# A change to a kernel

A Trainium2 kernel in raw Bass. Each change is traced through the code before it is run; then its result is given, and at the end why.

## The inputs

From the reference program:

~~~python
kernel_name = 'mk_audio_tower_d1_tok_audfeat768_r4_5dee88'
~~~

The reference program's inputs, by name, type and shape:

~~~text
x: float32 [64, 90, 250]
L0_tok_W: float32 [192, 1440]
L0_tok_b: float32 [192]
L0_attn_W_qkv: float32 [192, 576]
L0_attn_b_qkv: float32 [576]
L0_ffn_norm_scale: float32 [192]
L0_ffn_gate_w: float32 [16, 192]
L0_ffn_gate_b: float32 [16]
L0_ffn_mlp1_w: float32 [16, 768, 192]
L0_ffn_mlp1_b: float32 [16, 768]
L0_ffn_mlp2_w: float32 [16, 192, 384]
L0_ffn_mlp2_b: float32 [16, 192]
~~~

## The kernel

This version passes the check below. Parts that the changes do not touch are left out, as marked.

~~~python
from contextlib import ExitStack
import concourse.bass as bass
from concourse import mybir
F32 = mybir.dt.float32
F16 = mybir.dt.float16
I32 = mybir.dt.int32
U32 = mybir.dt.uint32
ALU = mybir.AluOpType
ACT = mybir.ActivationFunctionType
AX = mybir.AxisListType
CLIPS, CHANNELS, PATCH, SEQ = 64, 90, 16, 15
TOKENS = CLIPS * SEQ
TILES = 8
TT = TOKENS // TILES
FEAT = CHANNELS * PATCH
FC = 12
FK = FEAT // FC
H = 192
HC = 2
HK = H // HC
E, K, I = 16, 4, 384
IC = I // 128
SLOTS = 128
SLOT_BITS = 7
MT = TOKENS * K // SLOTS + E - 1
PAIRS = TILES * K
AHEAD = 2
EPS = 1e-5
LIMIT, ALPHA = 7.0, 1.702
SCALE = 1.0 / float(H) ** 0.5
OFF_CLIP = -1.0e30
ROW = H + E
W1E = HC * 2 * I
W2E = IC * H
RING = 3
GATHERS = 4
GROUP = 4
SETTLED = 12
HELD = 4
FIRST = (0, 2, 6, FC)
EARLY = TILES - 2
POOL_EVERY = 3
def audio_tower_kernel(nc, x, tok_w, tok_b, qkv_w, qk_b, v_b, norm_scale, gate_w, gate_b,
                       w1, b1, w2, b2, out):
    ctx = ExitStack()
    with ctx:
        def sb(name, shape, dt=F32):
            return ctx.enter_context(nc.sbuf_tensor(name, shape, dt))
        def sem(name):
            return ctx.enter_context(nc.semaphore(name))
        t_rows = nc.dram_tensor("t_rows", (TOKENS, ROW), F32).ap()
        w1_sb = sb("w1_sb", [128, E * W1E])
        w2_sb = sb("w2_sb", [128, E * W2E])
        tokw = sb("tokw", [128, FC * H])
        tokw_sb = tokw[0:FK, :].rearrange("p (c n) -> p c n", c=FC)
        qkvw = sb("qkvw", [128, HC * (3 * H + 2)])
        qkvw_sb = qkvw[0:HK, :].rearrange("p (c n) -> p c n", c=HC)
        gatew_sb = sb("gatew_sb", [HK, HC, E])
        b2_sb = sb("b2_sb", [E, H])
        tokb_sb = sb("tokb_sb", [TT, H])
        vb_sb = sb("vb_sb", [TT, H])
        qkb_sb = sb("qkb_sb", [HK, 4])
        nscale_sb = sb("nscale_sb", [TT, H])
        gateb_sb = sb("gateb_sb", [TT, E])
        ident = sb("ident", [128, 128])
        clip_mask = sb("clip_mask", [TT, TT])
        before = sb("before", [TT, SLOTS], F16)
        ones = sb("ones", [TT, SLOTS], F16)
        iota_e = sb("iota_e", [TT, E])
        iota_s = sb("iota_s", [TT, SLOTS], F16)
        token_id = sb("token_id", [TT, TILES])
        pad_row = sb("pad_row", [SLOTS, 2])
        lower = sb("lower", [E, TILES, E], F16)
        eps_sb = sb("eps_sb", [TT, 1])
        minus_half = sb("minus_half", [TT, 1])
        uc = sb("uc", [TT, 2, H])
        x_sb = sb("x_sb", [FK, RING * FC * TT])
        h = sb("h", [TT, TILES, H])
        hn_all = sb("hn_all", [128, TILES * H])
        hn = hn_all[0:TT, :].rearrange("p (i n) -> p i n", i=TILES)
        ln2_all = sb("ln2_all", [128, TILES * H])
        ln2 = ln2_all[0:TT, :].rearrange("p (i n) -> p i n", i=TILES)
        bn = sb("bn", [TT, TILES, 6])
        mv = sb("mv", [TT, TILES, 2])
        mv2 = sb("mv2", [TT, TILES, 2])
        var_eps = sb("var_eps", [TT, TILES])
        rstd = sb("rstd", [TT, TILES])
        var2 = sb("var2", [TT, TILES, 2])
        rstd2 = sb("rstd2", [TT, TILES, 2])
        hT = sb("hT", [HK, 2, HC, TT])
        tT = sb("tT", [HK, 2, HC, TT])
        key_all = sb("key_all", [128, 2 * HC * TT])
        key = key_all[0:HK, :].rearrange("p (b m t) -> p b m t", b=2, m=HC)
        fold = sb("fold", [HK, HC, H])
        fold_k = sb("fold_k", [HK, HC])
        fold_q = qkvw_sb[:, :, 3 * H + 1]
        fold_1 = sb("fold_1", [TT, 1])
        int_sb = key_all[:, 0:3 * 160].bitcast(I32).rearrange("p (a n) -> p a n", a=3)
        v = sb("v", [TT, 2, H + 1])
        sm = sb("sm", [TT, TT])
        nmax = sb("nmax", [TT, TILES])
        prob = sb("prob", [TT, TT])
        psums = sb("psums", [TT, TILES])
        rsum = sb("rsum", [TT, TILES])
        probT = sb("probT", [TT, TT])
        logits = sb("logits", [TT, TILES, E])
        top = sb("top", [TT, TILES, 8])
        topi = sb("topi", [TT, TILES, 8], U32)
        topif = sb("topif", [TT, TILES, K])
        nh = TILES * K * E
        hot = tokw[0:TT, 0:nh].rearrange("p (i k e) -> p i k e", i=TILES, k=K)
        prod = tokw[0:TT, nh:2 * nh].rearrange("p (i k e) -> p i k e", i=TILES, k=K)
        hot3 = tokw[0:TT, 0:nh].rearrange("p (c e) -> p c e", e=E)
        prod3 = tokw[0:TT, nh:2 * nh].rearrange("p (c e) -> p c e", e=E)
        mask = sb("mask", [TT, TILES, E], F16)
        dv = sb("dv", [TT, TILES, K])
        ev = sb("ev", [TT, TILES, K])
        es = sb("es", [TT, TILES])
        route = sb("route", [TT, TILES, K])
        comb = sb("comb", [TT, TILES, E])
        comb_prod = qkvw[0:TT, 0:K * TILES * E].rearrange("p (k i e) -> p k i e", k=K, i=TILES)
        combT = sb("combT", [E, TILES, TT])
        cnt_i = tokw[0:E, 2 * nh:2 * nh + 2 * TT].bitcast(I32).rearrange("p (a t) -> p a t", a=2)
        cnt_t = sb("cnt_t", [E, TT], F16)
        cnt_c = sb("cnt_c", [E, 1])
        upto = sb("upto", [E, E], F16)
        iota_c = sb("iota_c", [E, MT])
        ended = sb("ended", [E, MT], F16)
        o = K * TILES * E
        pos_i = qkvw[0:TT, o:o + 3 * PAIRS].bitcast(I32).rearrange("p (a c) -> p a c", a=3)
        pos_lo = qkvw[0:TT, o + 3 * PAIRS:o + 4 * PAIRS]
        pos_hi = qkvw[0:TT, o + 4 * PAIRS:o + 5 * PAIRS].bitcast(F16)[:, 0:PAIRS]
        owner = sb("owner", [1, -(-MT // GROUP) * GROUP], I32)
        pad_now = sb("pad_now", [SLOTS, MT])
        get_row = sb("get_row", [SLOTS, MT], U32)
        put_row = sb("put_row", [SLOTS, MT], U32)
        xg = [hn_all[:, c * ROW:(c + 1) * ROW] for c in range(GATHERS)]
        ysb = [hn_all[:, GATHERS * ROW + c * H:GATHERS * ROW + (c + 1) * H] for c in range(RING)]
        weight = sb("weight", [SLOTS, GATHERS])
        xT = sb("xT", [HK + 1, 2, HC, SLOTS])
        glu, lin, sig, gs = (ln2_all[:, n * I:(n + 1) * I] for n in range(4))
        aT = tokw[:, 2 * nh:2 * nh + 2 * I].rearrange("p (b n) -> p b n", b=2)
        x_ring = x_sb[:, :].rearrange("p (r c t) -> p r c t", r=RING, c=FC)
        half = x_sb[:, :].bitcast(F16)
        nl = PAIRS * SLOTS
        nr = PAIRS * MT
        lo_hot = half[:, 0:nl].rearrange("p (c s) -> p c s", c=PAIRS)
        hi_val = half[:, nl:nl + 2 * nr].rearrange("p (c v m) -> p c v m", c=PAIRS, v=2)
        o = (nl + 2 * nr) // 2
        stage = x_sb[0:HK + 1, 0:2 * W1E].rearrange("p (b c n) -> p b c n", b=2, c=HC)
        landed = x_sb[0:1, o:o + 2 * MT].bitcast(I32).rearrange("p (b m) -> p b m", b=2)
        before_it = x_sb[0:1, o + 2 * MT:o + 2 * (2 * MT + RING)].bitcast(I32).rearrange("p (b m) -> p b m", b=2)
        o += 2 * (2 * MT + RING)
        owned = x_sb[0:1, o:o + MT].bitcast(I32)
        bank = [ctx.enter_context(nc.psum_tensor(f"bank{n}", [128, 512], F32)) for n in range(8)]
        ps_emb = [bank[int(i == 1)][0:TT, 0:H] for i in range(TILES)]
        ps_hT = bank[2][0:HK, 0:HC * TT].rearrange("p (c t) -> p c t", c=HC)
        o = HC * (H + 1)
        ps_fold = bank[3][0:HK, 0:o].rearrange("p (c n) -> p c n", c=HC)
        ps_fold_k = bank[3][0:HK, o:o + HC]
        ps_fold_1 = bank[3][0:TT, o + HC:o + HC + 1]
        ps_key = bank[3][0:HK, 0:HC * TT].rearrange("p (c t) -> p c t", c=HC)
        ps_v = bank[4][0:TT, 0:H + 1]
        ps_s = bank[5][0:TT, 0:TT]
        ps_pT = bank[6][0:TT, 0:TT]
        ps_o = bank[7][0:TT, 0:H]
        late = [bank[int(i < TILES - 1)] for i in range(TILES)]
        ps_tT = [late[i][0:HK, 0:HC * TT].rearrange("p (c t) -> p c t", c=HC) for i in range(TILES)]
        ps_gate = [late[i][0:TT, HC * TT:HC * TT + E] for i in range(TILES)]
        ps_end = bank[7][0:E, 0:1]
        ps_owner = bank[7][0:1, 1:1 + MT]
        ps_rank = bank[4][0:TT, 0:TILES * E]
        ps_cnt = bank[5][0:E, 0:TT]
        ps_rows = bank[6][0:SLOTS, 0:2 * MT]
        ps_cT = [bank[n][0:E, 0:4 * TT].rearrange("p (c t) -> p c t", c=4) for n in (0, 1)]
        ps_b2 = [bank[n][0:TT, 0:2 * H].rearrange("p (c t) -> p c t", c=2) for n in (3, 2, 4, 5)]
        ps_glu = bank[0][:, 0:I]
        ps_lin = bank[1][:, 0:I]
        ps_xT = bank[3][0:HK, 0:HC * SLOTS].rearrange("p (c t) -> p c t", c=HC)
        ps_y = bank[4][:, 0:H]
        s_x = [sem(f"s_x{c}") for c in range(RING)]
        s_first = [sem(f"s_first{n}") for n in range(len(FIRST) - 1)]
        s_small = sem("s_small")
        s_qkvw = sem("s_qkvw")
        s_b1 = sem("s_b1")
        s_w = [sem(f"s_w{e}") for e in range(E)]
        s_ready = sem("s_ready")
        N_SMALL = 5
        s_tokb = sem("s_tokb")
        s_pool = sem("s_pool")
        s_const = sem("s_const")
        s_iotas = sem("s_iotas")
        s_emb = sem("s_emb")
        s_h = sem("s_h")
        s_stat = sem("s_stat")
        s_rstd = sem("s_rstd")
        s_hn = sem("s_hn")
        s_hT = sem("s_hT")
        s_hTc = sem("s_hTc")
        s_fold = sem("s_fold")
        s_foldc = sem("s_foldc")
        s_mask_c = sem("s_mask_c")
        s_key = sem("s_key")
        s_v = sem("s_v")
        s_keyc = sem("s_keyc")
        s_vc = sem("s_vc")
        s_s = sem("s_s")
        s_sm = sem("s_sm")
        s_nmax = sem("s_nmax")
        s_prob = sem("s_prob")
        s_pT = sem("s_pT")
        s_pTc = sem("s_pTc")
        s_o = sem("s_o")
        s_h2 = sem("s_h2")
        s_stat2 = sem("s_stat2")
        s_rstd2 = sem("s_rstd2")
        s_rms = sem("s_rms")
        s_vb = sem("s_vb")
        s_u = sem("s_u")
        s_t = sem("s_t")
        s_trow = sem("s_trow")
        s_tT = sem("s_tT")
        s_tTc = sem("s_tTc")
        s_gate = sem("s_gate")
        s_logit = sem("s_logit")
        s_top = sem("s_top")
        s_topi = sem("s_topi")
        s_rsum = sem("s_rsum")
        s_bn = sem("s_bn")
        s_dve = sem("s_dve")
        s_mask = sem("s_mask")
        s_rank = sem("s_rank")
        s_dv = sem("s_dv")
        s_ev = sem("s_ev")
        s_route = sem("s_route")
        s_comb = sem("s_comb")
        s_cT = sem("s_cT")
        s_cTc = sem("s_cTc")
        s_b2 = sem("s_b2")
        s_b2c = sem("s_b2c")
        s_cntc = sem("s_cntc")
        s_cnt = sem("s_cnt")
        s_end = sem("s_end")
        s_ended = sem("s_ended")
        s_own = sem("s_own")
        s_owner = sem("s_owner")
        s_apart = sem("s_apart")
        s_free = sem("s_free")
        s_uses = sem("s_uses")
        s_pos = sem("s_pos")
        s_hi = sem("s_hi")
        s_hi_val = sem("s_hi_val")
        s_hot = sem("s_hot")
        s_hot_pool = sem("s_hot_pool")
        s_rows = sem("s_rows")
        s_table = sem("s_table")
        s_base = sem("s_base")
        s_got = [sem(f"s_got{c}") for c in range(GATHERS)]
        s_put = [sem(f"s_put{c}") for c in range(RING)]
        s_base_out = sem("s_base_out")
        s_weight = sem("s_weight")
        s_xT = sem("s_xT")
        s_xTc = sem("s_xTc")
        s_glu = sem("s_glu")
        s_gluc = sem("s_gluc")
        s_sig = sem("s_sig")
        s_lin = sem("s_lin")
        s_linc = sem("s_linc")
        s_gs = sem("s_gs")
        s_a = sem("s_a")
        s_here = sem("s_here")
        s_stage_0 = sem("s_stage_0")
        s_stage_1 = sem("s_stage_1")
        s_y = sem("s_y")
        s_yc = sem("s_yc")
        def owners(engine, g):
            n = min(GROUP, MT - GROUP * g)
            _, found = nc.values_load_multi_w_load_instructions(
                owner[0:1, GROUP * g:GROUP * g + n], engines=[engine], min_val=0, max_val=E - 1,
                skip_runtime_bounds_check_because="owner is a count of 0 or more, held to E - 1")
            return found
        block = ctx.enter_context(nc.Block())
        @block.sync
        def _(sp):
            for n in range(len(FIRST) - 1):
                c = slice(FIRST[n], FIRST[n + 1])
                sp.dma_start(tokw_sb[:, c, :], tok_w[:, c, :]).then_inc(s_first[n], 16)
                sp.dma_start(x_ring[:, 0, c], x[0][:, c, :]).then_inc(s_first[n], 16)
            def load_expert(e):
                sp.dma_start(w1_sb[0:HK, e * W1E:(e + 1) * W1E], w1[e]).then_inc(s_w[e], 16)
                sp.dma_start(w2_sb[:, e * W2E:(e + 1) * W2E], w2[e]).then_inc(s_w[e], 16)
            sp.dma_start(tokb_sb[:, :], tok_b.broadcast_to([TT, H])).then_inc(s_tokb, 16)
            sp.dma_start(qkvw_sb[:, :, 0:3 * H + 1], qkv_w).then_inc(s_qkvw, 16)
            sp.dma_start(qkb_sb[:, :], qk_b).then_inc(s_qkvw, 16)
            sp.dma_start(vb_sb[:, :], v_b.broadcast_to([TT, H])).then_inc(s_small, 16)
            for i in range(1, TILES):
                if i >= RING:
                    sp.wait_ge(s_emb, i - RING + 1)
                sp.dma_start(x_ring[:, i % RING], x[i]).then_inc(s_x[i % RING], 16)
                if i == 1:
                    sp.dma_start(nscale_sb[:, :], norm_scale.broadcast_to([TT, H])).then_inc(s_small, 16)
                    sp.dma_start(gateb_sb[:, :], gate_b.broadcast_to([TT, E])).then_inc(s_small, 16)
                    sp.dma_start(gatew_sb[:, :, :], gate_w).then_inc(s_small, 16)
                    sp.dma_start(b2_sb[:, :], b2).then_inc(s_small, 16)
                if i == RING:
                    sp.dma_start(w1_sb[HK:HK + 1, :].rearrange("p (e c n) -> p e c n", e=E, c=HC)[:, :, HC - 1, :],
                                 b1).then_inc(s_b1, 16)
                if i > RING:
                    load_expert(i - RING - 1)
            for e in range(TILES - RING - 1, E):
                if e == E - HELD:
                    sp.wait_ge(s_b2c, 4)
                    sp.dma_start(out[0:TOKENS, :].rearrange("(i p) n -> p i n", p=TT), h[:, :, :]).then_inc(s_base_out, 16)
                load_expert(e)
            for e in range(E):
                sp.wait_ge(s_w[e], 32)
                sp.sem_inc(s_ready, 1)
            sp.wait_ge(s_base_out, 16)
            for c in range(RING):
                sp.wait_ge(s_put[c], 16 * len(range(c, MT, RING)))
        @block.gpsimd
        def _(pool):
            n = 0
            def link(ins):
                nonlocal n
                n += 1
                ins.then_inc(s_pool, 1)
                pool.wait_ge(s_pool, n)
            g = nc.gpsimd
            link(g.memset(eps_sb[:, :], EPS))
            link(g.memset(minus_half[:, :], -0.5))
            link(g.memset(ident[:, :], 0.0))
            g.affine_select(out=ident[:, :], in_=ident[:, :], compare_op=ALU.not_equal, fill=1.0, base=0,
                            pattern=[[-1, 128]], channel_multiplier=1).then_inc(s_const, 1)
            link(g.memset(clip_mask[:, :], 0.0))
            cm = clip_mask[:, :].rearrange("p (b w) -> p b w", w=SEQ)
            link(g.affine_select(out=cm, in_=cm, compare_op=ALU.is_ge, fill=OFF_CLIP, base=0,
                                 pattern=[[-SEQ, TT // SEQ], [0, SEQ]], channel_multiplier=1))
            g.affine_select(out=cm, in_=cm, compare_op=ALU.is_ge, fill=OFF_CLIP, base=SEQ - 1,
                            pattern=[[SEQ, TT // SEQ], [0, SEQ]], channel_multiplier=-1).then_inc(s_const, 1)
            g.memset(ones[:, :], 1.0).then_inc(s_const, 1)
            link(g.memset(before[:, :], 1.0))
            g.affine_select(out=before[:, :], in_=before[:, :], compare_op=ALU.is_ge, fill=0.0, base=-1,
                            pattern=[[1, SLOTS]], channel_multiplier=-1).then_inc(s_const, 1)
            link(g.memset(lower[:, :, :], float(SLOTS)))
            g.affine_select(out=lower[:, :, :], in_=lower[:, :, :], compare_op=ALU.is_ge, fill=0.0, base=-1,
                            pattern=[[0, TILES], [1, E]], channel_multiplier=-1).then_inc(s_const, 1)
            link(g.memset(upto[:, :], 1.0))
            g.affine_select(out=upto[:, :], in_=upto[:, :], compare_op=ALU.is_ge, fill=0.0, base=0,
                            pattern=[[1, E]], channel_multiplier=-1).then_inc(s_const, 1)
            pool.wait_ge(s_const, 6)
            g.memset(xT[HK:HK + 1, :, :, :], 1.0).then_inc(s_const, 1)
            pool.wait_ge(s_const, 7)
            g.iota(int_sb[:, 0, :], pattern=[[1, 160]], base=0, channel_multiplier=0).then_inc(s_iotas, 1)
            g.iota(int_sb[:, 1, 0:TILES], pattern=[[TT, TILES]], base=0, channel_multiplier=1).then_inc(s_iotas, 1)
            g.iota(int_sb[:, 2, 0:1], pattern=[[1, 1]], base=TOKENS, channel_multiplier=1).then_inc(s_iotas, 1)
            def root(i):
                pool.wait_ge(s_stat, i + 1)
                link(g.tensor_tensor(var_eps[:, i:i + 1], mv[:, i, 1:2], eps_sb[:, :], ALU.add))
                g.tensor_tensor(rstd[:, i:i + 1], var_eps[:, i:i + 1], minus_half[:, 0:1], ALU.pow).then_inc(s_rstd, 1)
            def v_bias(i):
                pool.wait_ge(s_hn, i + 1)
                g.tensor_tensor(h[:, i, :], h[:, i, :], vb_sb[:, :], ALU.add).then_inc(s_vb, 1)
            def root2(i):
                pool.wait_ge(s_stat2, i + 1)
                link(g.tensor_scalar(var2[:, i, 1:2], mv2[:, i, 1:2], 1.0 + EPS, EPS * EPS, ALU.mult, ALU.add))
                g.tensor_tensor(rstd2[:, i, 1:2], var2[:, i, 1:2], minus_half[:, 0:1], ALU.pow).then_inc(s_rms, 1)
                link(g.tensor_tensor(var2[:, i, 0:1], mv2[:, i, 1:2], eps_sb[:, :], ALU.add))
                g.tensor_tensor(rstd2[:, i, 0:1], var2[:, i, 0:1], minus_half[:, 0:1], ALU.pow).then_inc(s_rstd2, 1)
            def add_norm2(i):
                pool.wait_ge(s_rstd2, i + 1)
                link(g.tensor_scalar(ln2[:, i, :], h[:, i, :], mv2[:, i, 0:1], rstd2[:, i, 0:1],
                                     ALU.subtract, ALU.mult))
                pool.wait_ge(s_u, i + 1)
                g.tensor_tensor(h[:, i, :], h[:, i, :], ln2[:, i, :], ALU.add).then_inc(s_base, 1)
# ... lines 376 to 402 left out
            def gather(m, slot):
                g.indirect_dma_start(out=xg[slot], out_offset=None, in_=t_rows,
                                     in_offset=bass.IndirectOffsetOnAxis(ap=get_row[:, m:m + 1], axis=0),
                                     ).then_inc(s_got[slot], 16)
# ... lines 407 to 444 left out
            def copy_hT(i):
                act.wait_ge(s_hT, i + 1)
                if i >= 2:
                    act.wait_ge(s_v, i - 1)
                    act.wait_ge(s_s, i - 1)
                a.copy(hT[:, i % 2], ps_hT).then_inc(s_hTc, 1)
            def softmax(i):
                act.wait_ge(s_nmax, i + 1)
                if i >= 1:
                    act.wait_ge(s_pT, i)
                a.activation(prob[:, :], sm[:, :], ACT.Exp, bias=nmax[:, i:i + 1],
                             accum_out=psums[:, i:i + 1]).then_inc(s_prob, 1)
            def copy_pT(i):
                act.wait_ge(s_pT, i + 1)
                if i >= 1:
                    act.wait_ge(s_o, i)
                a.copy(probT[:, :], ps_pT).then_inc(s_pTc, 1)
            def copy_v(i):
                act.wait_ge(s_v, i + 1)
                if i >= 2:
                    act.wait_ge(s_o, i - 1)
                a.copy(v[:, i % 2, :], ps_v).then_inc(s_vc, 1)
            def copy_tT(i):
                act.wait_ge(s_tT, i + 1)
                if i >= 2:
                    act.wait_ge(s_gate, i - 1)
                a.copy(tT[:, i % 2], ps_tT[i]).then_inc(s_tTc, 1)
            def store_t(i):
                act.wait_ge(s_t, i + 1)
                act.dma_start(t_rows[i * TT:(i + 1) * TT, 0:H], hn[:, i, :]).then_inc(s_trow, 16)
# ... lines 475 to 507 left out
            def copy_xT(j):
                act.wait_ge(s_xT, j + 1)
                if j >= 2:
                    act.wait_ge(s_lin, j - 1)
                a.copy(xT[0:HK, j % 2], ps_xT).then_inc(s_xTc, 1)
            def copy_weight(j):
                if j >= GATHERS:
                    act.wait_ge(s_yc, j + 1 - GATHERS)
                slot = j % GATHERS
                a.copy(weight[:, slot:slot + 1], xg[slot][:, bass.ds(experts[j] + H, 1)]).then_inc(s_weight, 1)
            def stage_half(j):
                if j == 0:
                    act.wait_ge(s_rows, 1)
                act.wait_ge(s_here, min(j, SETTLED) + 1)
                if j >= 2:
                    act.wait_ge(s_lin, j - 1)
                if j % GROUP == 0:
                    experts.extend(owners(mybir.EngineType.Activation, j // GROUP))
                a.copy(stage[0:HK, j % 2, 0, :], w1_sb[0:HK, bass.ds(experts[j] * W1E, 2 * I)]).then_inc(s_stage_0, 1)
            def copy_y(j):
                act.wait_ge(s_y, j + 1)
                if j >= RING:
                    act.wait_ge(s_put[j % RING], 16 * (j // RING))
                act.wait_ge(s_weight, j + 1)
                slot = j % GATHERS
                a.activation(ysb[j % RING], ps_y, ACT.Copy, scale=weight[:, slot:slot + 1]).then_inc(s_yc, 1)
# ... lines 534 to 550 left out
        def _(dve):
            d = nc.vector
            n = 0
            def link(ins):
                nonlocal n
                n += 1
                ins.then_inc(s_dve, 1)
                dve.wait_ge(s_dve, n)
            dve.wait_ge(s_iotas, 3)
            d.tensor_copy(iota_e[:, :], int_sb[0:TT, 0, 0:E])
            d.tensor_copy(iota_s[:, :], int_sb[0:TT, 0, 0:SLOTS])
            d.tensor_copy(token_id[:, :], int_sb[0:TT, 1, 0:TILES])
            d.tensor_copy(iota_c[:, :], int_sb[0:E, 0, 0:MT])
# ... lines 564 to 566 left out
            def embed(i):
                dve.wait_ge(s_emb, i + 1)
                d.tensor_tensor(h[:, i, :], ps_emb[i], tokb_sb[:, :], ALU.add).then_inc(s_h, 1)
                dve.wait_ge(s_h, i + 1)
                link(d.bn_stats(bn[:, i, :], h[:, i, :]))
                d.bn_aggr(mv[:, i, :], bn[:, i, :]).then_inc(s_stat, 1)
            def normalise(i):
                dve.wait_ge(s_rstd, i + 1)
                d.tensor_scalar(hn[:, i, :], h[:, i, :], mv[:, i, 0:1], rstd[:, i:i + 1],
                                ALU.subtract, ALU.mult).then_inc(s_hn, 1)
            def scores(i):
                dve.wait_ge(s_s, i + 1)
                dve.wait_ge(s_vc, i + 1)
                if i >= 1:
                    dve.wait_ge(s_prob, i)
                d.scalar_tensor_tensor(out=sm[:, :], in0=ps_s, scalar=v[:, i % 2, H:H + 1], in1=clip_mask[:, :],
                                       op0=ALU.add, op1=ALU.add).then_inc(s_sm, 1)
                if i >= 1:
                    d.reciprocal(rsum[:, i - 1:i], psums[:, i - 1:i]).then_inc(s_rsum, 1)
                dve.wait_ge(s_sm, i + 1)
                d.tensor_reduce(nmax[:, i:i + 1], sm[:, :], AX.X, ALU.max, negate=True).then_inc(s_nmax, 1)
            def copy_key(i):
                dve.wait_ge(s_key, i + 1)
                if i >= 2:
                    dve.wait_ge(s_s, i - 1)
                d.scalar_tensor_tensor(out=key[:, i % 2], in0=ps_key, scalar=SCALE,
                                       in1=fold_k[:, :].unsqueeze(2).to_broadcast([HK, HC, TT]),
                                       op0=ALU.mult, op1=ALU.add).then_inc(s_keyc, 1)
            def add_gate_bias(j):
                dve.wait_ge(s_gate, j + 1)
                dve.wait_ge(s_rms, j + 1)
                d.scalar_tensor_tensor(out=logits[:, j, :], in0=ps_gate[j], scalar=rstd2[:, j, 1:2],
                                       in1=gateb_sb[:, :], op0=ALU.mult, op1=ALU.add).then_inc(s_logit, 1)
            def largest(j):
                dve.wait_ge(s_logit, j + 1)
                d.max(top[:, j, :], logits[:, j, :]).then_inc(s_top, 1)
            def their_experts(j):
                dve.wait_ge(s_top, j + 1)
                d.max_index(topi[:, j, :], top[:, j, :], logits[:, j, :]).then_inc(s_topi, 1)
# ... lines 606 to 625 left out
                d.scalar_tensor_tensor(out=uc[:, i % 2, :], in0=h[:, i, :], scalar=mv2[:, i, 0:1],
                                       in1=nscale_sb[:, :], op0=ALU.subtract, op1=ALU.mult).then_inc(s_u, 1)
            def normalise2(i):
                dve.wait_ge(s_rms, i + 1)
                dve.wait_ge(s_u, i + 1)
                d.tensor_scalar(hn[:, i, :], uc[:, i % 2, :], rstd2[:, i, 1:2], None, ALU.mult).then_inc(s_t, 1)
            for i in range(AHEAD):
                embed(i)
                normalise(i)
            def hots(lo, hi):
                c = slice(K * lo, K * hi)
                link(d.tensor_copy(topif[:, lo:hi, :], topi[:, lo:hi, 0:K]))
                link(d.tensor_tensor(hot3[:, c], topif[:, lo:hi, :].rearrange("p i k -> p (i k)").unsqueeze(2)
                                     .to_broadcast([TT, K * (hi - lo), E]),
                                     iota_e[:, :].unsqueeze(1).to_broadcast([TT, K * (hi - lo), E]), ALU.is_equal))
                with nc.allow_low_precision("counts of 0 and 1 are exact"):
                    d.tensor_reduce(mask[:, lo:hi, :], hot[:, lo:hi, :, :].rearrange("p i k e -> p i e k"), AX.X,
                                    ALU.add).then_inc(s_mask, 1)
            dve.wait_ge(s_const, 2)
            dve.wait_ge(s_small, 16 * N_SMALL)
            dve.wait_ge(s_foldc, 4)
            d.tensor_scalar(clip_mask[:, :], clip_mask[:, :], fold_1[:, :], None, ALU.add).then_inc(s_mask_c, 1)
            dve.wait_ge(s_mask_c, 1)
            for i in range(TILES + 2):
                if 1 <= i <= TILES:
                    scores(i - 1)
                if i >= 2:
                    residual_and_pick(i - 2, i - 4)
                if i + AHEAD < TILES:
                    embed(i + AHEAD)
                if i < TILES:
                    copy_key(i)
                if i == TILES:
                    dve.wait_ge(s_prob, TILES)
                    d.reciprocal(rsum[:, i - 1:i], psums[:, i - 1:i]).then_inc(s_rsum, 1)
                if i == TILES + 1:
                    dve.wait_ge(s_topi, EARLY)
                    hots(0, EARLY)
                if 2 <= i < TILES + 1:
                    normalise2(i - 2)
                if i + AHEAD < TILES:
                    normalise(i + AHEAD)
            normalise2(TILES - 1)
            for step in (add_gate_bias, largest):
                step(TILES - 2)
                step(TILES - 1)
            dve.wait_ge(s_top, TILES)
            d.tensor_tensor(dv[:, :, :], top[:, :, 0:K], top[:, :, 0:1].to_broadcast([TT, TILES, K]),
                            ALU.subtract).then_inc(s_dv, 1)
            their_experts(TILES - 2)
            their_experts(TILES - 1)
            dve.wait_ge(s_topi, TILES)
            hots(EARLY, TILES)
            dve.wait_ge(s_ev, 1)
            link(d.tensor_reduce(es[:, :], ev[:, :, :], AX.X, ALU.add))
            link(d.reciprocal(es[:, :], es[:, :]))
            d.tensor_tensor(route[:, :, :], ev[:, :, :], es[:, :].unsqueeze(2).to_broadcast([TT, TILES, K]),
                            ALU.mult).then_inc(s_route, 1)
            dve.wait_ge(s_cnt, 1)
            link(d.tensor_scalar(cnt_i[:, 0, :], ps_cnt, float(SLOTS - 1), None, ALU.add))
            link(d.tensor_scalar(cnt_i[:, 1, :], cnt_i[:, 0, :], SLOT_BITS, None, ALU.arith_shift_right))
            d.tensor_copy(cnt_t[:, :], cnt_i[:, 1, :]).then_inc(s_cntc, 1)
            dve.wait_ge(s_rank, 1)
            link(d.tensor_tensor(prod, hot, ps_rank.rearrange("p (i e) -> p i e", e=E).unsqueeze(2)
                                 .to_broadcast([TT, TILES, K, E]), ALU.mult))
            with nc.allow_low_precision("whole numbers"):
                link(d.tensor_reduce(pos_i[:, 0, :], prod3, AX.X, ALU.add))
            d.tensor_scalar(pos_i[:, 1, :], pos_i[:, 0, :], SLOTS - 1, None, ALU.bitwise_and)
            link(d.tensor_scalar(pos_i[:, 2, :], pos_i[:, 0, :], SLOT_BITS, None, ALU.arith_shift_right))
            d.tensor_copy(pos_lo, pos_i[:, 1, :]).then_inc(s_pos, 1)
            link(d.tensor_copy(pos_hi, pos_i[:, 2, :]))
            d.tensor_tensor(hi_val[:, :, 1, :], pos_hi.unsqueeze(2).to_broadcast([TT, PAIRS, MT]),
                            iota_s[:, 0:MT].unsqueeze(1).to_broadcast([TT, PAIRS, MT]),
                            ALU.is_equal).then_inc(s_hi, 1)
            dve.wait_ge(s_end, 1)
            link(d.tensor_copy(cnt_c[:, :], ps_end))
            d.tensor_scalar(ended[:, :], iota_c[:, :], cnt_c[:, 0:1], None, ALU.is_ge).then_inc(s_ended, 1)
            for c in [c for c in range(PAIRS) if c % POOL_EVERY < POOL_EVERY - 1]:
                d.tensor_scalar(lo_hot[:, c, :], iota_s[:, :], pos_lo[:, c:c + 1], None,
                                ALU.is_equal).then_inc(s_hot, 1)
            dve.wait_ge(s_own, 1)
            d.tensor_scalar(owner[:, 0:MT], ps_owner, float(E - 1), None, ALU.min).then_inc(s_owner, 1)
            d.tensor_copy(owned[:, :], ps_owner).then_inc(s_owner, 1)
            dve.wait_ge(s_base, TILES)
            for q in range(4):
                dve.wait_ge(s_b2, q + 1)
                d.tensor_tensor(h[:, 2 * q:2 * q + 2, :], h[:, 2 * q:2 * q + 2, :], ps_b2[q],
                                ALU.add).then_inc(s_b2c, 1)
            dve.wait_ge(s_rows, 1)
            d.tensor_copy(get_row[:, :], ps_rows[:, 0:MT]).then_inc(s_table, 1)
            link(d.tensor_scalar(pad_now[:, :], ps_rows[:, MT:2 * MT], pad_row[:, 1:2], pad_row[:, 0:1],
                                 ALU.mult, ALU.add))
            d.tensor_tensor(put_row[:, :], pad_now[:, :], ps_rows[:, 0:MT], ALU.add).then_inc(s_table, 1)
            dve.wait_ge(s_owner, 2)
            for back in (1, 2):
                d.tensor_tensor(landed[:, back - 1, back:MT], owned[:, back:MT], owned[:, 0:MT - back],
                                ALU.not_equal).then_inc(s_apart, 1)
            dve.wait_ge(s_apart, 2)
            dve.wait_ge(s_uses, 2)
            for back in (1, 2):
                ins = d.scalar_tensor_tensor(out=landed[:, back - 1, back:MT], in0=landed[:, back - 1, back:MT],
                                             scalar=16.0, in1=before_it[:, back - 1, 0:MT - back],
                                             op0=ALU.mult, op1=ALU.add)
            ins.then_inc(s_table, 1)
            experts = []
            def stage_half(j):
                dve.wait_ge(s_here, min(j, SETTLED) + 1)
                if j >= 2:
                    dve.wait_ge(s_lin, j - 1)
                if j % GROUP == 0:
                    experts.extend(owners(mybir.EngineType.DVE, j // GROUP))
                d.tensor_copy(stage[:, j % 2, 1, :],
                              w1_sb[0:HK + 1, bass.ds(experts[j] * W1E + 2 * I, 2 * I)]).then_inc(s_stage_1, 1)
            stage_half(0)
            for j in range(MT):
                if j + 1 < MT:
                    stage_half(j + 1)
                dve.wait_ge(s_glu, j + 1)
                if j >= 1:
                    dve.wait_ge(s_sig, j)
                    dve.wait_ge(s_gs, j)
                d.tensor_scalar(glu, ps_glu, LIMIT, None, ALU.min).then_inc(s_gluc, 1)
                dve.wait_ge(s_sig, j + 1)
                if j >= 1:
                    dve.wait_ge(s_a, j)
                d.tensor_tensor(gs, glu, sig, ALU.mult).then_inc(s_gs, 1)
                dve.wait_ge(s_lin, j + 1)
                d.tensor_scalar(lin, ps_lin, LIMIT, -LIMIT, ALU.min, ALU.max).then_inc(s_linc, 1)
                dve.wait_ge(s_linc, j + 1)
                dve.wait_ge(s_gs, j + 1)
                if j >= 2:
                    dve.wait_ge(s_y, j - 1)
                d.scalar_tensor_tensor(out=aT[:, j % 2], in0=lin, scalar=1.0, in1=gs,
                                       op0=ALU.add, op1=ALU.mult).then_inc(s_a, 1)
        @block.tensor
        def _(pe):
            t = nc.tensor
            def turn_h(i):
                pe.wait_ge(s_hn, i + 1)
                if i >= 1:
                    pe.wait_ge(s_hTc, i)
                for c in range(HC):
                    ins = t.transpose(ps_hT[:, c, :], hn[:, i, c * HK:(c + 1) * HK], ident[0:TT, 0:TT])
                ins.then_inc(s_hT, 1)
            def embed(i):
                if i >= 1:
                    pe.wait_ge(s_x[i % RING], 16 * (i // RING + (i % RING > 0)))
                if i >= 2:
                    pe.wait_ge(s_h, i if i > 2 else 1)
                for c in range(FC):
                    if i == 0 and c in FIRST:
                        pe.wait_ge(s_first[FIRST.index(c)], 32)
                    ins = t.matmul(ps_emb[i], x_ring[:, i % RING, c, :], tokw_sb[:, c, :],
                                   start=(c == 0), stop=(c == FC - 1))
                ins.then_inc(s_emb, 1)
            def fold_weights():
                def product(dst, lhs, rhs):
                    for c in range(HC):
                        ins = t.matmul(dst, lhs(c), rhs(c), start=(c == 0), stop=(c == HC - 1))
                    return ins
                for m in range(HC):
                    wq = lambda c: qkvw_sb[:, c, m * HK:(m + 1) * HK]
                    wk = lambda c: qkvw_sb[:, c, H + m * HK:H + (m + 1) * HK]
                    product(ps_fold[:, m, :], wq, lambda c: qkvw_sb[:, c, H:2 * H + 1])
                    product(ps_fold_k[:, m:m + 1], wk, lambda c: qkb_sb[:, c:c + 1])
                product(ps_fold_1, lambda c: qkb_sb[:, c:c + 1].to_broadcast([HK, TT]),
                        lambda c: qkb_sb[:, HC + c:HC + c + 1]).then_inc(s_fold, 1)
            def keys(i):
                pe.wait_ge(s_hTc, i + 1)
                if i == 0:
                    pe.wait_ge(s_foldc, 4)
                if i >= 1:
                    pe.wait_ge(s_keyc, i)
                for m in range(HC):
                    for c in range(HC):
                        ins = t.matmul(ps_key[:, m, :], fold[:, c, m * HK:(m + 1) * HK], hT[:, i % 2, c, :],
                                       start=(c == 0), stop=(c == HC - 1))
                ins.then_inc(s_key, 1)
            def value(i):
                if i >= 1:
                    pe.wait_ge(s_vc, i)
                for c in range(HC):
                    ins = t.matmul(ps_v, hT[:, i % 2, c, :], qkvw_sb[:, c, 2 * H + 1:3 * H + 2],
                                   start=(c == 0), stop=(c == HC - 1))
                ins.then_inc(s_v, 1)
            def score(i):
                pe.wait_ge(s_keyc, i + 1)
                if i >= 1:
                    pe.wait_ge(s_sm, i)
                for c in range(HC):
                    ins = t.matmul(ps_s, key[:, i % 2, c, :], hT[:, i % 2, c, :],
                                   start=(c == 0), stop=(c == HC - 1))
                ins.then_inc(s_s, 1)
            def turn_p(i):
                pe.wait_ge(s_prob, i + 1)
                if i >= 1:
                    pe.wait_ge(s_pTc, i)
                t.transpose(ps_pT, prob[:, :], ident[0:TT, 0:TT]).then_inc(s_pT, 1)
            def context(i):
                pe.wait_ge(s_pTc, i + 1)
                pe.wait_ge(s_vc, i + 1)
                if i >= 1:
                    pe.wait_ge(s_h2, i)
                t.matmul(ps_o, probT[:, :], v[:, i % 2, 0:H], start=True, stop=True).then_inc(s_o, 1)
            def turn_t(i):
                pe.wait_ge(s_u, i + 1)
                if 1 <= i < TILES - 1:
                    pe.wait_ge(s_logit, i)
                if i == TILES - 1:
                    pe.wait_ge(s_h, TILES)
                for c in range(HC):
                    ins = t.transpose(ps_tT[i][:, c, :], uc[:, i % 2, c * HK:(c + 1) * HK], ident[0:TT, 0:TT])
                ins.then_inc(s_tT, 1)
            def gate(i):
                pe.wait_ge(s_tTc, i + 1)
                for c in range(HC):
                    ins = t.matmul(ps_gate[i], tT[:, i % 2, c, :], gatew_sb[:, c, :],
                                   start=(c == 0), stop=(c == HC - 1))
                ins.then_inc(s_gate, 1)
            def count(lo, hi):
                for i in range(lo, hi):
                    ins = t.matmul(ps_cnt, mask[:, i, :], ones[:, 0:TT], start=(i == 0), stop=(i == TILES - 1))
                return ins
            embed(0)
            pe.wait_ge(s_qkvw, 32)
            fold_weights()
            pe.wait_ge(s_const, 7)
            turn_h(0)
            embed(1)
            pe.wait_ge(s_small, 16 * N_SMALL)
            for i in range(TILES + 2):
                if 1 <= i <= TILES:
                    score(i - 1)
                if i + AHEAD < TILES:
                    embed(i + AHEAD)
                if i < TILES:
                    keys(i)
                if 1 <= i <= TILES:
                    turn_p(i - 1)
                if i >= 3:
                    turn_t(i - 3)
                if i < TILES:
                    value(i)
                if 1 <= i <= TILES:
                    context(i - 1)
                if i + 1 < TILES:
                    turn_h(i + 1)
                if i == TILES + 1:
                    turn_t(TILES - 1)
                if i >= 3:
                    gate(i - 3)
            gate(TILES - 1)
            pe.wait_ge(s_mask, 1)
            count(0, EARLY)
            pe.wait_ge(s_mask, 2)
            count(EARLY, TILES).then_inc(s_cnt, 1)
            m2 = mask[:, :, :].rearrange("p i e -> p (i e)")
            t.matmul(ps_rank, before[:, 0:TT], m2, start=True, stop=False)
            for s in range(1, TILES):
                t.matmul(ps_rank[:, s * E:TILES * E], ones[:, 0:TT], m2[:, 0:(TILES - s) * E],
                         start=False, stop=False)
            pe.wait_ge(s_cntc, 1)
            t.matmul(ps_rank, cnt_t[:, :], lower[:, :, :].rearrange("p i e -> p (i e)"),
                     start=False, stop=True).then_inc(s_rank, 1)
            t.matmul(ps_end, upto[:, :], cnt_t[:, 0:1], start=True, stop=True).then_inc(s_end, 1)
            pe.wait_ge(s_comb, 1)
            pe.wait_ge(s_logit, TILES)
            for n in range(2):
                for i in range(4):
                    ins = t.transpose(ps_cT[n][:, i, :], comb[:, 4 * n + i, :], ident[0:TT, 0:TT])
                ins.then_inc(s_cT, 1)
            def bias2(q):
                pe.wait_ge(s_cTc, q // 2 + 1)
                for i in range(2):
                    ins = t.matmul(ps_b2[q][:, i, :], combT[:, 2 * q + i, :], b2_sb[:, :],
                                   start=True, stop=True)
                ins.then_inc(s_b2, 1)
            bias2(0)
            bias2(1)
            pe.wait_ge(s_ended, 1)
            t.matmul(ps_owner, ones[0:E, 0:1], ended[:, :], start=True, stop=True).then_inc(s_own, 1)
            pe.wait_ge(s_pos, 1)
            for q in range(2, 4):
                bias2(q)
            for c in range(PAIRS):
                if c % K == 0:
                    by_pool = (c + K) // POOL_EVERY
                    pe.wait_ge(s_hot, c + K - by_pool)
                    pe.wait_ge(s_hot_pool, by_pool)
                    pe.wait_ge(s_hi_val, c // K + 1)
                ins = t.matmul(ps_rows, lo_hot[:, c, :], hi_val[:, c, :, :],
                               start=(c == 0), stop=(c == PAIRS - 1))
            ins.then_inc(s_rows, 1)
            pe.wait_ge(s_b1, 16)
            experts = []
            def turn_x(j):
                pe.wait_ge(s_got[j % GATHERS], 16 * (j // GATHERS + 1))
                for c in range(HC):
                    ins = t.transpose(ps_xT[:, c, :], xg[j % GATHERS][:, c * HK:(c + 1) * HK], ident[:, :])
                ins.then_inc(s_xT, 1)
            def here(j):
                if j < SETTLED:
                    pe.wait_ge(s_ready, pe.value_load(owner[0:1, j:j + 1], min_val=0, max_val=E - 1) + 1)
                if j == SETTLED:
                    pe.wait_ge(s_ready, E)
                if j <= SETTLED:
                    pe.sem_inc(s_here, 1)
            def up(j, part, dst):
                for m in range(IC):
                    for c in range(HC):
                        rows = HK + (c == HC - 1)
                        o = part * I + m * 128
                        ins = t.matmul(dst[:, m * SLOTS:(m + 1) * SLOTS], stage[0:rows, j % 2, c, o:o + 128],
                                       xT[0:rows, j % 2, c, :], start=(c == 0), stop=(c == HC - 1))
                return ins
            def down(j):
                pe.wait_ge(s_a, j + 1)
                if j >= 1:
                    pe.wait_ge(s_yc, j)
                for c in range(IC):
                    ins = t.matmul(ps_y, aT[:, j % 2, c * SLOTS:(c + 1) * SLOTS], w2_sb[:, bass.ds(experts[j] * W2E + c * H, H)],
                                   start=(c == 0), stop=(c == IC - 1))
                ins.then_inc(s_y, 1)
            pe.wait_ge(s_owner, 1)
            here(0)
            here(1)
            pe.wait_ge(s_b2c, 1)
            turn_x(0)
            experts.extend(owners(mybir.EngineType.PE, 0))
            for j in range(MT):
                if j + 2 < MT:
                    here(j + 2)
                pe.wait_ge(s_stage_0, j + 1)
                pe.wait_ge(s_stage_1, j + 1)
                pe.wait_ge(s_xTc, j + 1)
                if j >= 1:
                    pe.wait_ge(s_gluc, j)
                up(j, 0, ps_glu).then_inc(s_glu, 1)
                if j + 1 < MT:
                    if (j + 1) % GROUP == 0:
                        experts.extend(owners(mybir.EngineType.PE, (j + 1) // GROUP))
                    if j == 0:
                        pe.wait_ge(s_b2c, 4)
                    turn_x(j + 1)
                if j >= 1:
                    pe.wait_ge(s_linc, j)
                up(j, 1, ps_lin).then_inc(s_lin, 1)
                if j >= 1:
                    down(j - 1)
            down(MT - 1)
def kernel(**inputs):
    import numpy as np
    import concourse.bacc as bacc
    from concourse.bass_utils import run_bass_kernel_spmd
    a = {k: np.asarray(v) for k, v in inputs.items()}
    x = a["x"][:, :, :SEQ * PATCH].reshape(TILES, CLIPS // TILES, CHANNELS, SEQ, PATCH)
    x = x.transpose(0, 2, 4, 1, 3).reshape(TILES, FC, FK, TT).transpose(0, 2, 1, 3)
    w1 = a["L0_ffn_mlp1_w"].reshape(E, I, 2, HC, HK).transpose(0, 4, 3, 2, 1).reshape(E, HK, W1E)
    b1 = a["L0_ffn_mlp1_b"].reshape(E, I, 2).transpose(0, 2, 1).reshape(1, E, 2 * I)
    w2 = a["L0_ffn_mlp2_w"].reshape(E, H, IC, 128).transpose(0, 3, 2, 1).reshape(E, 128, W2E)
    w = a["L0_attn_W_qkv"]
    arrays = {
        "x": x,
        "tok_w": a["L0_tok_W"].reshape(H, FC, FK).transpose(2, 1, 0),
        "tok_b": a["L0_tok_b"].reshape(1, H),
        "qkv_w": np.concatenate([w[:, 0:H].T.reshape(HC, HK, H), w[:, H:2 * H].T.reshape(HC, HK, H),
                                 a["L0_attn_b_qkv"][H:2 * H].reshape(HC, HK, 1),
                                 w[:, 2 * H:].reshape(HC, HK, H)], axis=2).transpose(1, 0, 2),
        "qk_b": a["L0_attn_b_qkv"][:2 * H].reshape(4, HK).transpose(1, 0),
        "v_b": a["L0_attn_b_qkv"][2 * H:].reshape(1, H),
        "norm_scale": a["L0_ffn_norm_scale"].reshape(1, H),
        "gate_w": a["L0_ffn_gate_w"].reshape(E, HC, HK).transpose(2, 1, 0),
        "gate_b": a["L0_ffn_gate_b"].reshape(1, E),
        "w1": w1,
        "b1": b1,
        "w2": w2,
        "b2": a["L0_ffn_mlp2_b"],
    }
    arrays = {f"in_{k}": np.ascontiguousarray(v) for k, v in arrays.items()}
    nc = bacc.Bacc("TRN2", target_bir_lowering=False, num_devices=1)
    args = [nc.dram_tensor(k, v.shape, mybir.dt.from_np(v.dtype), kind="ExternalInput").ap()
            for k, v in arrays.items()]
    out = nc.dram_tensor("out", (TOKENS + SLOTS, H), F32, kind="ExternalOutput").ap()
    audio_tower_kernel(nc, *args, out)
    r = run_bass_kernel_spmd(nc, [arrays], core_ids=[0])
    return r.results[0]["out"][:TOKENS].reshape(CLIPS, SEQ, H)
~~~

## The check

Each version is built for the chip and then run in the instruction-level simulator with its race detector on. The run must end, and the outputs must be finite and agree with the reference within bounds. A version can fail by a data race, a semaphore race, a deadlock, NaN or inf, wrong values, a read of memory that it has not written, or a refusal by the build. The simulator fills memory that was never written with NaN and refuses most reads of bytes that still belong to an earlier tile.

## Change 1, to the kernel above

~~~diff
--- before.py
+++ after.py
@@ -38,6 +38,7 @@
 SETTLED = 12
 HELD = 4
 FIRST = (0, 2, 6, FC)
+FILL = (5, 5, 9)
 EARLY = TILES - 2
 POOL_EVERY = 3
 def audio_tower_kernel(nc, x, tok_w, tok_b, qkv_w, qk_b, v_b, norm_scale, gate_w, gate_b,
@@ -174,6 +175,7 @@
         ps_rows = bank[6][0:SLOTS, 0:2 * MT]
         ps_cT = [bank[n][0:E, 0:4 * TT].rearrange("p (c t) -> p c t", c=4) for n in (0, 1)]
         ps_b2 = [bank[n][0:TT, 0:2 * H].rearrange("p (c t) -> p c t", c=2) for n in (3, 2, 4, 5)]
+        ps_busy = bank[7][:, 384:384 + SLOTS]
         ps_glu = bank[0][:, 0:I]
         ps_lin = bank[1][:, 0:I]
         ps_xT = bank[3][0:HK, 0:HC * SLOTS].rearrange("p (c t) -> p c t", c=HC)
@@ -760,6 +762,9 @@
         @block.tensor
         def _(pe):
             t = nc.tensor
+            def keep_busy(n):
+                for _ in range(n):
+                    t.matmul(ps_busy, ident[:, :], ident[:, :], start=True, stop=True)
             def turn_h(i):
                 pe.wait_ge(s_hn, i + 1)
                 if i >= 1:
@@ -774,6 +779,7 @@
                     pe.wait_ge(s_h, i if i > 2 else 1)
                 for c in range(FC):
                     if i == 0 and c in FIRST:
+                        keep_busy(FILL[FIRST.index(c)])
                         pe.wait_ge(s_first[FIRST.index(c)], 32)
                     ins = t.matmul(ps_emb[i], x_ring[:, i % RING, c, :], tokw_sb[:, c, :],
                                    start=(c == 0), stop=(c == FC - 1))
@@ -846,6 +852,7 @@
                 for i in range(lo, hi):
                     ins = t.matmul(ps_cnt, mask[:, i, :], ones[:, 0:TT], start=(i == 0), stop=(i == TILES - 1))
                 return ins
+            pe.wait_ge(s_const, 1)
             embed(0)
             pe.wait_ge(s_qkvw, 32)
             fold_weights()
@@ -877,6 +884,7 @@
             gate(TILES - 1)
             pe.wait_ge(s_mask, 1)
             count(0, EARLY)
+            keep_busy(8)
             pe.wait_ge(s_mask, 2)
             count(EARLY, TILES).then_inc(s_cnt, 1)
             m2 = mask[:, :, :].rearrange("p i e -> p (i e)")
@@ -888,6 +896,7 @@
             t.matmul(ps_rank, cnt_t[:, :], lower[:, :, :].rearrange("p i e -> p (i e)"),
                      start=False, stop=True).then_inc(s_rank, 1)
             t.matmul(ps_end, upto[:, :], cnt_t[:, 0:1], start=True, stop=True).then_inc(s_end, 1)
+            keep_busy(6)
             pe.wait_ge(s_comb, 1)
             pe.wait_ge(s_logit, TILES)
             for n in range(2):
@@ -913,6 +922,8 @@
                     pe.wait_ge(s_hot, c + K - by_pool)
                     pe.wait_ge(s_hot_pool, by_pool)
                     pe.wait_ge(s_hi_val, c // K + 1)
+                    if c > 0:
+                        keep_busy(1)
                 ins = t.matmul(ps_rows, lo_hot[:, c, :], hi_val[:, c, :, :],
                                start=(c == 0), stop=(c == PAIRS - 1))
             ins.then_inc(s_rows, 1)
@@ -949,6 +960,7 @@
             pe.wait_ge(s_owner, 1)
             here(0)
             here(1)
+            keep_busy(14)
             pe.wait_ge(s_b2c, 1)
             turn_x(0)
             experts.extend(owners(mybir.EngineType.PE, 0))
~~~

### Trace

1. The hunks, in order.
 - `FILL = (5, 5, 9)` is a constant.
 - `ps_busy = bank[7][:, 384:384 + SLOTS]` is 128 partitions, fp32 columns 384..511 of bank 7.
 - `keep_busy(n)` issues n matmuls `ident` x `ident` into `ps_busy`, with no increment.
 - `embed(0)` gets 5, 5 and 9 fillers at c = 0, 2, 6. A new `pe.wait_ge(s_const, 1)` precedes it.
 - 8 fillers follow `count(0, EARLY)`, and 6 follow the `ps_end` matmul.
 - 1 filler goes in at c = 4, 8, ..., 28 of the `ps_rows` loop.
 - 14 fillers go in before `pe.wait_ge(s_b2c, 1)`.

2. Operands. `ident` is [128, 128] fp32 in SBUF and the output is 128 fp32 columns, 512 bytes, inside one 2 KiB bank. Columns 384..511 start after `ps_o` (0..191), `ps_end` (0) and `ps_owner` (1..45, MT = 45). No bytes are shared, and nobody reads `ps_busy`. The matmul is legal.

3. Is `ident` complete at the first filler? `link(g.memset(ident...))` is waited for, then the `affine_select` carries the first `s_const` increment. The later increments come from the same Pool queue, each behind further Pool work, and the ident one is the first issued. PE waits for 1 before `embed(0)`. Nothing on Pool needs PE before that point, so the wait is met. `ident` is not rewritten in the printed lines.

4. Does `start=True` damage an open group? By the Trainium skill's PSUM page, the first matmul clears the written bits of its whole bank over the quadrants written. Fillers fall inside the open groups `ps_emb[0]` (bank 0), `ps_cnt` (bank 5) and `ps_rows` (bank 6). All fillers go to bank 7, whose users `ps_o`, `ps_end` and `ps_owner` are single matmuls with start and stop both True. No accumulation is lost and the values hold.

5. Fillers in `embed(0)`: no bank 7 reader exists yet, since `context(0)` comes much later on PE. The 8 fillers after `count(0, EARLY)` sit behind `pe.wait_ge(s_mask, 1)`. DVE issues `hots(0, EARLY)` at i = 9, after `residual_and_pick(7, 5)`. That function is partly left out; its printed end reads `h[:, i, :]` and increments `s_u`, and `turn_t(7)` waited for `s_u` 8. Provided the hidden lines form h from `ps_o` before that, its last read is over. This site raises no finding.

6. The 6 fillers after `ps_end`. PE: `t.matmul(ps_end, ...).then_inc(s_end, 1)`, then six writes of bank 7, partitions 0..127. DVE: `dve.wait_ge(s_end, 1)` then `link(d.tensor_copy(cnt_c[:, :], ps_end))`, a read of bank 7 on partitions 0..15. Which wait holds the fillers until that read ends? The next PE waits, `s_comb` and `s_logit`, come after the fillers; the first PE wait covering the read is `pe.wait_ge(s_ended, 1)`, further on. In the other direction, `s_end` fires before the fillers and they increment nothing. So the DVE read and the PE writes in bank 7, quadrant 0 are unordered. The PSUM page states that a different address in the same bank and quadrant still collides, so disjoint columns do not help.

7. The `ps_rows` loop. `ps_owner` is written before it with `s_own`. At c = 28, by_pool = 32 // 3 = 10, so PE waits `s_hot` 22, `s_hot_pool` 10 and `s_hi_val` 8. DVE's list holds 32 - 10 = 22 entries, so `s_hot` 22 is its last `lo_hot`; the next DVE instructions are `dve.wait_ge(s_own, 1)` and two reads of `ps_owner` in bank 7. PE's filler is released by the same event that lets DVE move on. No PE wait between `s_own` and this filler names `s_owner`. Here overlap in real time is also likely, at partition 0. Fillers at c = 4..24 need only lower `s_hot` counts and can run late too.

8. The 14 fillers follow `pe.wait_ge(s_owner, 1)`. That covers only the `owner` read; `d.tensor_copy(owned[:, :], ps_owner)` raises `s_owner` to 2 and may still run. `here(0)` and `here(1)` wait for `s_ready`, which does not depend on it. This is a third unordered pair in bank 7.

9. Does the surrounding code treat banks as the unit? `turn_t(i)` waits for `s_logit` i although `ps_tT` uses columns 0..239 and `ps_gate` 240..255, so it keeps PE out of a bank that DVE reads.

10. Weighing. No added wait can block, values stay right and operands are legal. The first fault met is step 6: filler matmuls in bank 7 against DVE's read of `ps_end`, unordered on every schedule; the `ps_owner` reads follow with probable overlap. The forecast is a data race by PSUM bank conflict.

Verdict before the run: it fails with a data race (chance of passing: 10 in 100).

### Result

The version failed with a data race.

~~~text
PsumBankConflict: PSUM bank conflict (core 0): DVE READ(bank7) and the earlier PE WRITE(bank7) both use PSUM bank 7, partitions 0-31, and nothing orders them: the earlier instruction is PE instruction #285 and engine DVE is only synchronized with PE instructions through #279.
Prior Instruction I-5132 :  PE Matmult out=[dt.float32@bank7_set+384:[[512, 128], [1, 128]]] in=[dt.float32@ident_set:[[128, 128], [1, 128]], dt.float32@ident_set:[[128, 128], [1, 128]]] start_tensor_calc=True stop_tensor_calc=True tile_size=(128, 128) tile_position=(0, 0) 
Current Instruction I-3485 : DVE TensorCopy wait:S[s_end]>=1 out=[dt.float32@cnt_c_set:[[1, 16], [1, 1]]] in=[dt.float32@bank7_set:[[512, 16], [1, 1]]]  update:S[s_dve]++1
~~~

## Trying a fix

Step 6: PE #285 (I-5132) is the sixth filler; DVE's `cnt_c` copy (I-3485) is synchronized only through #279, the `ps_end` matmul. Fillers from there on, including those of steps 7 and 8, need a bank without unfinished readers: bank 0, not bank 7.

~~~diff
--- before.py
+++ after.py
@@ -176,5 +176,5 @@
         ps_cT = [bank[n][0:E, 0:4 * TT].rearrange("p (c t) -> p c t", c=4) for n in (0, 1)]
         ps_b2 = [bank[n][0:TT, 0:2 * H].rearrange("p (c t) -> p c t", c=2) for n in (3, 2, 4, 5)]
-        ps_busy = bank[7][:, 384:384 + SLOTS]
+        ps_busy = [bank[n][:, 384:384 + SLOTS] for n in (7, 0)]
         ps_glu = bank[0][:, 0:I]
         ps_lin = bank[1][:, 0:I]
@@ -763,7 +763,7 @@
         def _(pe):
             t = nc.tensor
-            def keep_busy(n):
+            def keep_busy(n, b=0):
                 for _ in range(n):
-                    t.matmul(ps_busy, ident[:, :], ident[:, :], start=True, stop=True)
+                    t.matmul(ps_busy[b], ident[:, :], ident[:, :], start=True, stop=True)
             def turn_h(i):
                 pe.wait_ge(s_hn, i + 1)
@@ -897,5 +897,5 @@
                      start=False, stop=True).then_inc(s_rank, 1)
             t.matmul(ps_end, upto[:, :], cnt_t[:, 0:1], start=True, stop=True).then_inc(s_end, 1)
-            keep_busy(6)
+            keep_busy(6, 1)
             pe.wait_ge(s_comb, 1)
             pe.wait_ge(s_logit, TILES)
@@ -924,5 +924,5 @@
                     pe.wait_ge(s_hi_val, c // K + 1)
                     if c > 0:
-                        keep_busy(1)
+                        keep_busy(1, 1)
                 ins = t.matmul(ps_rows, lo_hot[:, c, :], hi_val[:, c, :, :],
                                start=(c == 0), stop=(c == PAIRS - 1))
@@ -961,5 +961,5 @@
             here(0)
             here(1)
-            keep_busy(14)
+            keep_busy(14, 1)
             pe.wait_ge(s_b2c, 1)
             turn_x(0)
~~~

At the six fillers, `s_mask` 2 covers the `ps_gate[7]` read and `s_tTc` 8 the `ps_tT[7]` read in bank 0. `bias2(2)` waits for `s_cTc` 2, so the `ps_cT` copies are likely over before the later fillers; `ps_glu` comes after them. No open group lies in bank 0 and no wait is added. The first two sites stay in bank 7. The risk is the left-out copy of `ps_cT`; it weighs little. Chance of passing: 90 in 100.

The patched version passed the check.

The passing run confirms that bank 0 removes the conflict at the six fillers; it was not run on a chip. The patch cures the fault: every filler stays and no wait is added. The cause wrongly counts step 8's fillers: `here(0)` already held them behind the `owned` read. Safety in bank 0 leans on the left-out `ps_cT` copy. Issuing the six before the `ps_end` matmul would also order them.

## Why change 1 failed

The deciding rule is on the Trainium skill's PSUM page and in the message: two engines must be ordered per bank and 32-partition quadrant, whatever the columns. The original kernel made no PE write to bank 7 between `ps_end` and `pe.wait_ge(s_ended, 1)`, and none after `ps_owner`. A chip would be exposed too (not run): where the read and a filler overlap in time, the page gives `PSUM_COLLISION`, status 1004 and mostly wrong data for the read.

The trace in hindsight. Steps 4 and 6 hold, and step 6 decided it. Step 8 is false where it says that `s_ready` does not depend on the `owned` copy and calls that pair unordered. SP raises `s_ready` only after its `sp.wait_ge(s_b2c, 4)`, and DVE raises `s_b2c` after the two `ps_owner` reads in its queue, so `here(0)` already holds the 14 fillers back.

Step 5 leaned on the partly left-out `residual_and_pick`. The patched version keeps those 8 fillers in bank 7 and passed, so the run bears that site out. Step 7 named further unordered pairs, fillers against the two `ps_owner` reads. The failing run stopped earlier, so they were not shown, and the lines that raise `s_hot_pool` are left out; the patched version lacks these pairs, since those fillers go to bank 0.

To carry over. When filler matmuls are added on PE, check every other engine's read or write of the target bank and quadrant, not only the columns. For each, find the PE wait that puts it before the filler, or the wait on the other engine that puts it after the filler. A semaphore raised just before the filler releases the reader but does not hold back the filler.
